# A change to a kernel

A Trainium2 kernel in raw Bass. Each change is traced through the code before it is run; then its result is given, and at the end why.

## The inputs

From the reference program:

~~~python
kernel_name = 'mk_xattn_ffn_d2_seqx_r4_843b65'
~~~

The reference program's inputs, by name, type and shape:

~~~text
x: float32 [2, 512, 256]
ctx_1024: float32 [2, 1024, 256]
fside_Bx16xSxS2_0: float32 [2, 16, 512, 1024]
fside_SxS2_0: float32 [512, 1024]
mask_1x1xSxS2_bk1: bool [1, 1, 512, 1024]
mask_BxS2_bf0: bool [2, 1024]
L0_xattn_Wq: float32 [256, 256]
L0_xattn_bq: float32 [256]
L0_xattn_Wk: float32 [256, 256]
L0_xattn_bk: float32 [256]
L0_xattn_Wv: float32 [256, 256]
L0_xattn_bv: float32 [256]
L0_xattn_Wo: float32 [256, 256]
L0_xattn_bo: float32 [256]
L0_ffn_router_w: float32 [256, 8]
L0_ffn_w0_kernel: float32 [8, 256, 1368]
L0_ffn_w1_kernel: float32 [8, 256, 1368]
L0_ffn_wo_kernel: float32 [8, 1368, 256]
L1_xattn_Wq: float32 [256, 256]
L1_xattn_bq: float32 [256]
L1_xattn_Wk: float32 [256, 256]
L1_xattn_bk: float32 [256]
L1_xattn_Wv: float32 [256, 256]
L1_xattn_bv: float32 [256]
L1_xattn_Wo: float32 [256, 256]
L1_xattn_bo: float32 [256]
L1_ffn_conf_w: float32 [8, 256]
L1_ffn_conf_b: float32 [8]
L1_ffn_gate_w: float32 [8, 1024, 256]
L1_ffn_up_w: float32 [8, 1024, 256]
L1_ffn_down_w: float32 [8, 256, 1024]
L1_ffn_wealth: float32 [8]
~~~

## The kernel

This version passes the check below. Parts that the changes do not touch are left out, as marked.

~~~python
from contextlib import ExitStack, contextmanager
import concourse.bass as bass
from concourse import mybir
F32 = mybir.dt.float32
BF16 = mybir.dt.bfloat16
U8 = mybir.dt.uint8
U32 = mybir.dt.uint32
I32 = mybir.dt.int32
ALU = mybir.AluOpType
ACT = mybir.ActivationFunctionType
AX = mybir.AxisListType
P = 128
B, SQ, SK, D = 2, 512, 1024, 256
NH, DH = 16, 16
TOK = B * SQ
NT = TOK // P
# ... lines 17 to 19 left out
HG = 4
NG = NH // HG
E0, H0, CAP = 8, 1368, 32
# ... lines 23 to 38 left out
class Prog:
    def __init__(self, nc, t):
        self.nc, self.t, self.sems = nc, t, []
    def sem(self, name):
        s = self.nc.alloc_semaphore(name=name)
        self.sems.append(s)
        return s
# ... lines 46 to 54 left out
    def sb(self, ctx, name, shape, dt):
        return ctx.enter_context(self.nc.sbuf_tensor(name, shape, dt))
    def banks(self, ctx, name, n):
        return ctx.enter_context(self.nc.psum_tensor(name, [P, n, 512], F32))
def identities(pr, pool, zero, done):
    nc = pr.nc
    nc.gpsimd.memset(pr.ident[:], 0.0).then_inc(zero, 1)
# ... lines 62 to 64 left out
    nc.gpsimd.affine_select(out=pr.ident[:], in_=pr.ident[:], compare_op=ALU.not_equal, fill=1.0,
# ... lines 66 to 69 left out
    nc.gpsimd.tensor_copy(pr.ident_bf[:], pr.ident[:]).then_inc(done, 1)
    for p in range(3):
        blk = slice(32 * p, 32 * p + 32)
        pool.wait_ge(done, 3 + p)
        nc.gpsimd.tensor_copy(pr.ident3[blk], pr.ident[blk, blk]).then_inc(done, 1)
# ... lines 75 to 77 left out
class RowPass:
    def __init__(self, pr, c, l, m, tag):
        self.pr, self.l, self.m = pr, l, m
        self.junk = pr.sb(c, f"junk{tag}", [P, 2, 512], F32)
        self.ps = pr.banks(c, f"s_ps{tag}", 2)
        self.ready, self.done = pr.sem(f"s_ready{tag}"), pr.sem(f"mx_done{tag}")
        self.step = pr.sem(f"row_step{tag}")
    def scores(self, pe, jobs):
        for u, j in jobs:
            i, b = divmod(u, B)
            h, half, qt = j // 8, j % 8 // 4, j % 4
            pe.wait_ge(self.done, u * 32 + j + 1)
            pe.matmul(self.ps[:, j % 2], stack(self.pr.Q[b], MROW, i % 2, h, slice(qt * P, (qt + 1) * P)),
                      stack(self.pr.K[b], MROW, i % 2, h, slice(half * 512, (half + 1) * 512)),
                      start=True, stop=True).then_inc(self.ready, 1)
    def maxima(self, dve, jobs):
        mx = self.m.mx
        for u, j in jobs:
# ... lines 96 to 103 left out
            self.pr.nc.vector.tensor_tensor_reduce(out=self.junk[:, j % 2], in0=self.ps[:, j % 2],
                                                   in1=self.m.bias_rows[:, qt, half * 512:(half + 1) * 512],
                                                   scale=1.0, scalar=first, op0=ALU.add, op1=ALU.max,
                                                   accum_out=mx[:, b, h, qt, half:half + 1]).then_inc(self.done, 1)
def row_plan(before):
    after = [(u, j) for u in range(1, NU) for j in range(32)]
    plan = {(-1, 0): after[:before]}
    at = before
    for u in range(NU):
        for kt in range(KT):
# ... lines 114 to 116 left out
            plan[u, kt] = after[at:n]
            at = max(at, n)
# ... lines 119 to 121 left out
class RowRing:
    BANKS = 3
    def __init__(self, pr, c, l, m, first, plan):
        self.pr, self.l, self.m, self.first = pr, l, m, first
        self.junk = pr.sb(c, f"junk{l}", [P, self.BANKS, 512], F32)
        self.ps = pr.banks(c, f"s_ps{l}", self.BANKS)
# ... lines 128 to 151 left out
    def scores(self, pe, jobs):
        for u, j in jobs:
            i, b = divmod(u, B)
            h, half, qt = j // 8, j % 8 // 4, j % 4
            self.free(pe, "job", u, j)
            pe.matmul(self.ps[:, self.bank("job", u, j)],
                      stack(self.pr.Q[b], MROW, i % 2, h, slice(qt * P, (qt + 1) * P)),
                      stack(self.pr.K[b], MROW, i % 2, h, slice(half * 512, (half + 1) * 512)),
                      start=True, stop=True).then_inc(self.ready, 1)
    def maxima(self, dve, jobs):
        mx = self.m.mx
        for u, j in jobs:
# ... lines 164 to 170 left out
            self.pr.nc.vector.tensor_tensor_reduce(out=self.junk[:, self.bank("job", u, j)],
                                                   in0=self.ps[:, self.bank("job", u, j)],
                                                   in1=self.m.bias_rows[:, qt, half * 512:(half + 1) * 512],
                                                   scale=1.0, scalar=first, op0=ALU.add, op1=ALU.max,
# ... lines 175 to 191 left out
    def write(self, act, u, c2):
        i, b = divmod(u, B)
# ... lines 194 to 215 left out
        self.pr, self.m = pr, m
# ... lines 217 to 236 left out
def opening(pr, m):
    nc, t = pr.nc, pr.t
    with pr.stage() as c:
# ... lines 240 to 258 left out
        kq_ps = pr.banks(c, "kq_ps", 3)
        v_ps = pr.banks(c, "v_ps", 2)
        row = RowPass(pr, c, 0, m, "_first")
# ... lines 262 to 268 left out
        s_stats, s_mv, s_var, s_root = (pr.sem(f"an0_{x}") for x in ("stats", "mv_done", "var_done", "root_done"))
# ... lines 270 to 291 left out
        with nc.Block() as block:
# ... lines 293 to 356 left out
            def _(pool):
# ... lines 358 to 377 left out
                g.iota(pr.place[:], pattern=[[1, CAP]], base=0, channel_multiplier=0,
# ... lines 379 to 392 left out
            def _(pe):
# ... lines 394 to 413 left out
                def turn(half):
                    for j in range(2):
# ... lines 416 to 418 left out
                        for i in range(2):
                            for k in range(DT):
                                mm = pe.transpose(v_ps[:, j, (k * 2 + i) * P:(k * 2 + i + 1) * P],
                                                  pr.y[:, 4 * half + 2 * j + i, k * P:(k + 1) * P], pr.ident[:])
# ... lines 423 to 433 left out
                for n in range(24):
                    pe.transpose(kq_ps[:, 2, 0:P], pr.ident[:], pr.ident[:])
# ... lines 436 to 464 left out
            def _(act):
# ... lines 466 to 468 left out
                for i in range(4):
                    cols = slice(i * 512, (i + 1) * 512)
                    act.dma_start(ctxT[:, :, cols],
                                  t["ctxT"][:, cols].rearrange("(t p) n -> p t n", p=P)).then_inc(ctx_in[i], 16)
                def deviation(half):
                    act.wait_ge(s_var, half + 1)
                    h = slice(half * NT // 2, (half + 1) * NT // 2)
# ... lines 476 to 533 left out
            def _(dve):
                v = nc.vector
                def statistics(half):
                    h = slice(half * NT // 2, (half + 1) * NT // 2)
                    dve.wait_ge(x_in[half], 16)
                    for i in range(half * NT // 2, (half + 1) * NT // 2):
                        v.bn_stats(pr.stats[:, i], pr.x[:, i]).then_inc(s_stats, 1)
                    for i in range(half * NT // 2, (half + 1) * NT // 2):
                        dve.wait_ge(s_stats, i + 1)
                        v.bn_aggr(mv[:, i], pr.stats[:, i]).then_inc(s_mv, 1)
                    dve.wait_ge(s_mv, (half + 1) * NT // 2)
                    v.tensor_scalar(var[:, h], mv[:, h, 1], EPS, None, ALU.add).then_inc(s_var, 1)
                def scale(half):
                    h = slice(half * NT // 2, (half + 1) * NT // 2)
# ... lines 548 to 554 left out
                    v.tensor_scalar(root[:, h], root[:, h], -0.5, 1.5, ALU.mult, ALU.add).then_inc(s_rstd, 1)
# ... lines 556 to 562 left out
                def remainder(n):
# ... lines 564 to 566 left out
                    v.scalar_tensor_tensor(out=rest[:, n % 3], in0=kq_ps[:, n % 3], scalar=bias(n), in1=part(n, 0),
                                           op0=ALU.add, op1=ALU.subtract).then_inc(rest_done, 1)
                def value_out(n):
                    dve.wait_ge(v_ready, n + 1)
                    v.tensor_tensor(m.vals[:, n], v_ps[:, n % 2, 0:D], bv[:], ALU.add).then_inc(v_done, 1)
# ... lines 572 to 593 left out
class NormSteps:
    def __init__(self, pr, c, tag):
        self.pr, self.tag = pr, tag
# ... lines 597 to 603 left out
    def vector(self, dve):
        nc, pr = self.pr.nc, self.pr
        for i in range(NT):
            nc.vector.bn_aggr(self.mv[:, i], pr.stats[:, i]).then_inc(self.s_mv, 1)
# ... lines 608 to 614 left out
        nc.vector.tensor_scalar(self.root[:], self.root[:], -0.5, 1.5, ALU.mult, ALU.add).then_inc(self.s_rstd, 1)
# ... lines 616 to 621 left out
    def pool(self, pool):
        pool.wait_ge(self.s_mv, NT)
        self.pr.nc.gpsimd.tensor_scalar(self.var[:], self.mv[:, :, 1], EPS, None, ALU.add).then_inc(self.s_var, 1)
    def tensor(self, pe, ps, use=None):
        for j in range(NT // 2):
# ... lines 627 to 629 left out
            for i in range(2):
                for k in range(DT):
                    mm = pe.transpose(ps[:, j % 2, (k * 2 + i) * P:(k * 2 + i + 1) * P],
                                      self.pr.y[:, 2 * j + i, k * P:(k + 1) * P], self.pr.ident[:])
# ... lines 634 to 652 left out
def bias_in(eng, dst, src, done):
    for i in range(2):
        at = slice(i * HG * DH, (i + 1) * HG * DH)
        eng.dma_start(dst[at], src[at].rearrange("(h d) t -> d h t", h=HG)).then_inc(done, 16)
# ... lines 657 to 670 left out
def keys_out(pr, sp, l, parts, done, i, b):
    dst = scratch(pr, "k_scr", l, i, b, SK)
    at = i % 2 * HG * DH
    for p in range(3):
        sp.dma_start(dst[:, p], parts[at:at + HG * DH, p, i // 2, b * SK:(b + 1) * SK]).then_inc(done[i][b], 16)
def queries_out(pr, sp, l, m, i, b):
    dst = scratch(pr, "q_scr", l, i, b, SQ)
    at = i % 2 * HG * DH
    for p in range(3):
        sp.dma_start(dst[:, p], m.q_parts[at:at + HG * DH, p, i // 2, b * SQ:(b + 1) * SQ]).then_inc(m.q_out[i][b], 16)
class Queries:
# ... lines 682 to 684 left out
        self.pr, self.m, self.tps, self.qps = pr, m, tps, qps
# ... lines 686 to 697 left out
    def part(self, n, p):
        dt, ch = divmod(n, self.CH)
# ... lines 700 to 707 left out
        pr, m, t = self.pr, self.m, self.pr.t
# ... lines 709 to 733 left out
    def tensor(self, pe):
        self.norm.tensor(pe, self.tps)
        pe.wait_ge(self.wq_done, 1)
        for n in range(self.NQ):
            dt, ch = divmod(n, self.CH)
# ... lines 739 to 785 left out
def attend(pr, l, m):
    nc, t = pr.nc, pr.t
    with pr.stage() as c:
# ... lines 789 to 792 left out
        row = RowRing(pr, c, l, m, 1 - l, plan)
        st_ps = pr.banks(c, f"st_ps{l}", 4)
        o_ps = pr.banks(c, f"o_ps{l}", 1)
# ... lines 796 to 806 left out
        with nc.Block() as block:
            @block.sync
            def _(sp):
# ... lines 810 to 824 left out
                for u in range(2 * B, NU):
                    sp.wait_ge(st_ready, (u - 3) * 16)
                    passed(sp, sp_step)
                    stacks(*divmod(u, B))
# ... lines 829 to 834 left out
            def _(pool):
# ... lines 836 to 861 left out
                if l == 1:
                    ask.pool(pool)
                    row.fill(pool)
                    def add_bias(n):
                        pool.wait_ge(v_read, 4 * n + 4)
                        nc.gpsimd.tensor_tensor(m.vals[:, 4 * n:4 * n + 4], m.vals[:, 4 * n:4 * n + 4],
                                                m.bv[:].unsqueeze(1).broadcast_to([P, 4, D]),
                                                ALU.add).then_inc(v_sum, 1)
# ... lines 870 to 879 left out
                for u in range(NU):
                    if u + 1 < NU:
                        i, b = divmod(u + 1, B)
# ... lines 883 to 888 left out
                nc.gpsimd.tensor_tensor(pr.x[:], pr.x[:], m.bo[:].unsqueeze(1).broadcast_to([P, NT, D]),
                                        ALU.add).then_inc(x_bias, 1)
                pool.wait_ge(x_bias, 1)
            @block.tensor
            def _(pe):
                pe.sem_inc(pv_done, 2)
                def head_scores(u, kt, h):
                    i, b = divmod(u, B)
                    if h % 2 == 0:
                        pe.wait_ge(exp_done, u * 16 + kt * 2 + h // 2 + 1)
                        if kt == 0:
                            row.written(pe, u, h // 2)
                    pe.matmul(st_ps[:, h], stack(K[b], ROWS, i % 2, h, slice(kt * P, (kt + 1) * P)),
                              stack(Q[b], ROWS, i % 2, h, slice(0, SQ)), start=True, stop=False)
                def head_bias(kt, h):
                    if l == 0:
                        mm = pe.matmul(st_ps[:, h], pr.ident_bf[:], m.bias_hi[:, kt], start=False, stop=True)
                    else:
                        for j in range(4):
                            mm = pe.matmul(st_ps[32 * j:32 * j + 32, h], pr.ident3[:], m.bias3[:, j, kt],
                                           start=False, stop=True)
                    if h % 2:
                        mm.then_inc(st_ready, 1)
                def weigh(u, kt):
                    pe.wait_ge(exp_done, u * 16 + 2 * kt + 4)
                    if kt == 0:
                        pe.wait_ge(evac_done, u + 2)
                        pe.wait_ge(v_copied, u + 1)
                    for h in range(HG):
                        mm = pe.matmul(o_ps[32 * h:32 * h + 32, 0], V[u % B][:, kt, h], prob[:, kt % 2, h],
                                       start=(kt == 0), stop=(kt == KT - 1))
                    mm.then_inc(pv_done, 1)
                def value(n):
                    if n >= 4:
                        pe.wait_ge(v_read, n - 3)
                    else:
                        pe.wait_ge(ask.hi_done, n + 1)
                    for k in range(DT):
                        mm = pe.matmul(st_ps[:, n % 4, 0:D], m.ctx[:, k, n * P:(n + 1) * P], m.wv[:, k],
                                       start=(k == 0), stop=(k == DT - 1))
                    mm.then_inc(v_ready, 1)
                def stay_warm(n):
# ... lines 931 to 936 stand in the diff
                if l == 0:
                    pe.sem_inc(row.ready, 32 + len(plan[-1, 0]))
                    pe.wait_ge(load[1], 16 * N_DMA)
                else:
                    pe.wait_ge(m.pad_in, 16 * B)
                    pe.wait_ge(m.ctx_in, 48)
                    for n in range(B * KT):
                        row.scores(pe, [(0, 2 * n), (0, 2 * n + 1)])
                        value(n)
                        if n == 12:
                            row.turn(pe, 0, 0)
                    stay_warm(4)
                    row.turn(pe, 0, 1)
                    pe.wait_ge(load[1], 16 * N_DMA)
                    pe.wait_ge(m.bias3_in, 48)
                    pe.wait_ge(v_read, B * KT)
                def step(u, kt):
                    jobs = plan[u, kt]
                    for v, j in jobs:
                        if j == 0:
                            pe.wait_ge(load[v % B], (v // B + 1) * (16 * N_DMA))
                    if l == 0:
                        head_scores(u, kt, 0)
                        head_bias(kt, 0)
                        head_scores(u, kt, 1)
                        head_bias(kt, 1)
                        row.scores(pe, jobs[:1])
                        head_scores(u, kt, 2)
                        head_bias(kt, 2)
                        row.scores(pe, jobs[1:2])
                        head_scores(u, kt, 3)
                        head_bias(kt, 3)
                        row.scores(pe, jobs[2:3])
                    else:
                        head_scores(u, kt, 0)
                        row.scores(pe, jobs[:1])
                        head_scores(u, kt, 1)
                        head_scores(u, kt, 2)
                        row.scores(pe, jobs[1:2])
                        head_scores(u, kt, 3)
                        row.scores(pe, jobs[2:3])
# ... lines 978 to 981 left out
                    if kt or u:
                        weigh(*divmod(u * KT + kt - 1, KT))
# ... lines 984 to 989 left out
            def _(act):
# ... lines 991 to 1002 left out
                def evacuate(u):
                    i, b = divmod(u, B)
# ... lines 1005 to 1030 left out
def project(pr, c, l, m):
    nc = pr.nc
    sums = pr.sb(c, f"sums{l}", [P, 2, NH], F32)
# ... lines 1034 to 1036 left out
    o_ps = pr.banks(c, f"o_tok_ps{l}", 3)
    t_ps = pr.banks(c, f"o_T_ps{l}", 2)
    y_ps = pr.banks(c, f"y_ps{l}", 2)
    o_ready, sum_done, rec_done, o_done = (pr.sem(f"{x}{l}") for x in ("o_ready", "sum_done", "rec_done", "o_done"))
    t_ready, t_done, y_ready, x_done = (pr.sem(f"{x}{l}") for x in ("t_ready", "t_done", "y_ready", "x_done"))
    with nc.Block() as block:
        @block.tensor
        def _(pe):
            def to_tokens(i):
                b, q = divmod(i, QT)
                if i >= 3:
                    pe.wait_ge(o_done, i - 2)
                for g in range(NG):
                    mm = pe.transpose(o_ps[:, i % 3, g * P:(g + 1) * P], m.out[:, g, b, q * P:(q + 1) * P], pr.ident[:])
                mm.then_inc(o_ready, 1)
            def back(i):
# ... lines 1053 to 1055 left out
                for k in range(DT):
                    mm = pe.transpose(t_ps[:, i % 2, k * P:(k + 1) * P], o[:, i % 2, k * P:(k + 1) * P], pr.ident[:])
                mm.then_inc(t_ready, 1)
            def output(i):
# ... lines 1060 to 1062 left out
                for k in range(DT):
                    mm = pe.matmul(y_ps[:, i % 2, 0:D], oT[:, i % 2, k], m.wo[:, k], start=(k == 0), stop=(k == DT - 1))
                mm.then_inc(y_ready, 1)
# ... lines 1066 to 1076 left out
        def _(act):
            for i in range(NT):
                act.wait_ge(t_ready, i + 1)
                if i >= 2:
                    act.wait_ge(y_ready, i - 1)
# ... lines 1082 to 1084 left out
        def _(dve):
            def add(i):
                dve.wait_ge(y_ready, i + 1)
                nc.vector.tensor_tensor(pr.x[:, i], pr.x[:, i], y_ps[:, i % 2, 0:D], ALU.add).then_inc(x_done, 1)
                if i >= 1:
                    statistics(i - 1)
            def statistics(i):
                dve.wait_ge(x_done, i + 1)
                nc.vector.bn_stats(pr.stats[:, i], pr.x[:, i])
            for i in range(NT):
                heads = o_ps[:, i % 3].rearrange("p (h r) -> p h r", h=NH)
                dve.wait_ge(o_ready, i + 1)
                nc.vector.tensor_scalar(sums[:, i % 2], heads[:, :, DH], 1e-30 if l == 0 else 0.0, None,
                                        ALU.max).then_inc(sum_done, 1)
                dve.wait_ge(sum_done, i + 1)
                nc.vector.reciprocal(rec[:, i % 2], sums[:, i % 2]).then_inc(rec_done, 1)
# ... lines 1101 to 1106 left out
                if i >= 2:
                    add(i - 2)
            add(NT - 2)
            add(NT - 1)
            statistics(NT - 1)
def attention_memory(pr, c, l):
    m = Mem()
    m.vals = pr.sb(c, f"vals_all{l}", [P, B * KT, D], F32)
    m.bias_rows = pr.sb(c, f"bias_rows{l}", [P, QT, SK], F32 if l else BF16)
    m.mx = pr.sb(c, f"mx{l}", [P, 2, HG, QT, 2], F32)
    m.mneg = pr.sb(c, f"mneg{l}", [P, 2, 2 * QT], F32)
    m.mrest = pr.sb(c, f"mrest{l}", [P, 2, 2 * QT], F32)
    m.mpart = pr.sb(c, f"mpart{l}", [P, 2, 2 * QT, 4], BF16)
    m.q_out = [[pr.sem(f"q_out{l}{i}{b}") for b in range(B)] for i in range(NG)]
    if l == 0:
        m.bias_hi = pr.sb(c, "bias_hi", [P, KT, SQ], BF16)
    else:
        m.bias3 = pr.sb(c, "bias3", [3 * 32, 4, KT, SQ], BF16)
    m.wo = pr.sb(c, f"wo{l}", [P, DT, D], F32)
    m.bo = pr.sb(c, f"bo{l}", [P, D], F32)
    m.wo_in = pr.sem(f"wo_in{l}")
    if l == 1:
        m.warm = pr.sb(c, "exp_warm", [P, 8], F32)
        m.wv = pr.sb(c, "wv1", [P, DT, D], F32)
        m.bv = pr.sb(c, "bv1", [P, D], F32)
        m.pad_in, m.ctx_in, m.rows_in, m.bias3_in = (pr.sem(x) for x in ("pad_row_in", "ctx1_in", "rows_in", "bias3_in"))
    return m
def attention_layer(pr, l):
    with pr.stage() as c:
        m = attention_memory(pr, c, l)
        if l == 0:
            opening(pr, m)
            m.out = pr.sb(c, "o_all0", [P, NG, B, SQ], F32)
        else:
            m.q_parts = pr.sb(c, "q_parts1", [P, 3, DT, TOK], BF16)
            m.out = pr.sb(c, "o_all1", [P, NG, B, SQ], F32)
            m.ctx = m.out[:].rearrange("p g b q -> p (g b q)").rearrange("p (t n) -> p t n", t=DT)
        attend(pr, l, m)
        project(pr, c, l, m)
def moe_capacity(pr):
    nc, t = pr.nc, pr.t
    HJ = [(j * P, min(P, H0 - j * P)) for j in range((H0 + P - 1) // P)]
    NJ = len(HJ)
    with pr.stage() as c:
        w0 = [pr.sb(c, f"w0_{s}", [P, DT, H0], F32) for s in range(2)]
        w1 = [pr.sb(c, f"w1_{s}", [P, DT, H0], F32) for s in range(2)]
# ... lines 1153 to 1158 stand in the diff
            sp.dma_start(w1[s][:], t["w1"][e].rearrange("(t p) h -> p t h", p=P)).then_inc(w_in[s], 16)
            full = (NJ - 1) * P
            sp.dma_start(w2[s][:, 0:NJ - 1], t["w2"][e, 0:full].rearrange("(j p) m -> p j m", p=P)).then_inc(w_in[s], 16)
            sp.dma_start(w2[s][0:H0 - full, NJ - 1], t["w2"][e, full:H0]).then_inc(w_in[s], 16)
        with pr.stage() as c1:
            norm = NormSteps(pr, c1, "fn0")
            rw = pr.sb(c1, "router", [P, DT, E0], F32)
            g3 = lambda name: pr.sb(c1, name, [P, NT, E0], F32)
            g2 = lambda name: pr.sb(c1, name, [P, NT], F32)
            raw, tmp, only, rest = g3("raw"), g3("gate_tmp"), g3("gate_only"), g3("gate_rest")
            first, second, amount = g3("first"), g3("second"), [g3("amount0"), g3("amount1")]
            top, low, gate, where = g2("top"), g2("low"), [g2("gate0"), g2("gate1")], g2("where")
            spot = [pr.sb(c1, f"spot{k}", [P, NT, CAP], F32) for k in range(2)]
            comb = pr.sb(c1, "comb", [P, NT, E0, CAP], F32)
            disp = pr.sb(c1, "disp", [P, NT, E0, CAP], F32)
# ... lines 1174 to 1179 stand in the diff
            prod_done, comb_done, disp_done, ct_ready, ct_done, d_ready, d_done = (
                pr.sem(x) for x in ("amount_done", "comb_done", "disp_done", "ct_ready", "ct_done", "d_ready", "d_done"))
            with nc.Block() as block:
                @block.sync
                def _(sp):
                    sp.dma_start(rw[:], t["router"].rearrange("(t p) e -> p t e", p=P)).then_inc(r_in, 16)
                    load_weights(sp, 0, 0)
                    load_weights(sp, 1, 1)
                @block.gpsimd
                def _(pool):
                    norm.pool(pool)
                @block.tensor
                def _(pe):
                    def logits(j):
                        pe.wait_ge(r_in, 16)
                        pe.wait_ge(norm.s_yT, j + 1)
                        for g in (2 * j, 2 * j + 1):
                            for k in range(DT):
                                mm = pe.matmul(rps[:, 0, g * E0:(g + 1) * E0], pr.yT[:, k, g * P:(g + 1) * P], rw[:, k],
                                               start=(k == 0), stop=(k == DT - 1))
                        mm.then_inc(l_ready, 1)
                    norm.tensor(pe, tps, logits)
                    pe.wait_ge(m1_done, 1)
                    pe.matmul(rps[:, 1, 0:NT * E0], pr.lower[:], first[:].rearrange("p g e -> p (g e)"),
                              start=True, stop=True).then_inc(p1_ready, 1)
                    pe.wait_ge(m1k_done, 1)
                    pe.matmul(rps[:, 2, 0:NT * E0], pr.lower[:], second[:].rearrange("p g e -> p (g e)"),
                              start=True, stop=False)
                    pe.matmul(rps[:, 2, 0:NT * E0], pr.ones[:], first[:].rearrange("p g e -> p (g e)"),
                              start=False, stop=True).then_inc(p2_ready, 1)
                    for g in range(NT):
                        pe.wait_ge(disp_done, g + 1)
                        if g >= 2:
                            pe.wait_ge(d_done, g - 1)
                        for k in range(DT):
                            mm = pe.matmul(dps[:, g % 2, k * 256:(k + 1) * 256], pr.y[:, g, k * P:(k + 1) * P],
                                           disp[:, g].rearrange("p e c -> p (e c)"), start=True, stop=True)
                        mm.then_inc(d_ready, 1)
                    for j in range(NT // 2):
                        if j >= 2:
                            pe.wait_ge(ct_done, j - 1)
                        for i in range(2):
                            for h in range(2):
                                mm = pe.transpose(tps[:, j % 2, (h * 2 + i) * P:(h * 2 + i + 1) * P],
# ... lines 1224 to 1229 stand in the diff
                    act.wait_ge(x_sub, 1)
                    nc.scalar.activation(raw[:], raw[:], ACT.Exp).then_inc(x_exp, 1)
                    for g in range(NT):
                        act.wait_ge(d_ready, g + 1)
                        nc.scalar.activation(ein[:, :, :, g * CAP:(g + 1) * CAP],
                                             dps[:, g % 2].rearrange("p (k e c) -> p k e c", k=DT, e=E0),
                                             ACT.Copy).then_inc(d_done, 1)
                    act.wait_ge(d_done, NT)
                @block.vector
                def _(dve):
                    v = nc.vector
                    count = [0]
                    def link(ins):
                        count[0] += 1
                        ins.then_inc(g_step, 1)
                        dve.wait_ge(g_step, count[0])
                    over_e = lambda a: a.unsqueeze(2).broadcast_to([P, NT, E0])
                    order = pr.desc[:].unsqueeze(1).broadcast_to([P, NT, E0])
                    def best(src, one_hot):
                        link(v.tensor_reduce(top[:], src[:], AX.X, ALU.max))
                        link(v.tensor_tensor(tmp[:], src[:], over_e(top[:]), ALU.is_equal))
                        link(v.tensor_tensor(tmp[:], tmp[:], order, ALU.mult))
                        link(v.tensor_reduce(low[:], tmp[:], AX.X, ALU.max))
                        link(v.tensor_tensor(one_hot[:], order, over_e(low[:]), ALU.is_equal))
                    def keep(k, one_hot, counted):
                        link(v.tensor_scalar(tmp[:], counted, float(CAP), None, ALU.is_lt))
                        link(v.tensor_tensor(one_hot[:], one_hot[:], tmp[:], ALU.mult))
                        if k == 0:
                            v.tensor_copy(where[:], top[:]).then_inc(m1k_done, 1)
                        link(v.tensor_tensor(tmp[:], one_hot[:], counted, ALU.mult))
                        link(v.tensor_reduce(where[:], tmp[:], AX.X, ALU.add))
                        link(v.tensor_tensor(amount[k][:], one_hot[:], over_e(gate[k][:]), ALU.mult))
                        link(v.tensor_tensor(spot[k][:], pr.place[:].unsqueeze(1).broadcast_to([P, NT, CAP]),
                                             where[:].unsqueeze(2).broadcast_to([P, NT, CAP]), ALU.is_equal))
                    norm.vector(dve)
                    dve.wait_ge(l_ready, NT // 2)
                    logits = rps[:, 0, 0:NT * E0].rearrange("p (g e) -> p g e", g=NT)
                    link(v.tensor_reduce(top[:], logits, AX.X, ALU.max))
                    v.tensor_tensor(raw[:], logits, over_e(top[:]), ALU.subtract).then_inc(x_sub, 1)
                    dve.wait_ge(x_exp, 1)
                    link(v.tensor_reduce(low[:], raw[:], AX.X, ALU.add))
                    link(v.reciprocal(low[:], low[:]))
                    link(v.tensor_tensor(raw[:], raw[:], over_e(low[:]), ALU.mult))
                    best(raw, first)
                    link(v.tensor_copy(gate[0][:], top[:]))
                    v.tensor_scalar(only[:], first[:], -1.0, 1.0, ALU.mult, ALU.add).then_inc(m1_done, 1)
                    dve.wait_ge(m1_done, 1)
                    link(v.tensor_tensor(rest[:], raw[:], only[:], ALU.mult))
                    best(rest, second)
                    link(v.tensor_copy(gate[1][:], top[:]))
                    dve.wait_ge(p1_ready, 1)
                    keep(0, first, rps[:, 1, 0:NT * E0].rearrange("p (g e) -> p g e", g=NT))
                    dve.wait_ge(p2_ready, 1)
                    keep(1, second, rps[:, 2, 0:NT * E0].rearrange("p (g e) -> p g e", g=NT))
                    for g in range(NT + 2):
                        if g < NT:
                            for k, dst in enumerate((comb, disp)):
                                v.tensor_tensor(dst[:, g], amount[k][:, g].unsqueeze(2).broadcast_to([P, E0, CAP]),
                                                spot[k][:, g].unsqueeze(1).broadcast_to([P, E0, CAP]),
                                                ALU.mult).then_inc(prod_done, 1)
                        if 1 <= g <= NT:
                            dve.wait_ge(prod_done, 2 * g)
                            v.tensor_tensor(comb[:, g - 1], comb[:, g - 1], disp[:, g - 1], ALU.add).then_inc(comb_done, 1)
                        if g >= 2:
                            dve.wait_ge(comb_done, g - 1)
                            v.tensor_scalar(disp[:, g - 2], comb[:, g - 2], 0.0, None, ALU.not_equal).then_inc(disp_done, 1)
                    for j in range(NT // 2):
# ... lines 1297 to 1320 stand in the diff
                for b in range(B):
                    k_stack(pr, sp, 1, 0, b)
                with sp.Fori(1, E0 // 2) as i:
                    for s in range(2):
                        sp.wait_ge(e_ready, i * 2 + s - 1)
# ... lines 1326 to 1337 stand in the diff
                    for s in range(2):
                        e = i * 2 + s
                        pe.wait_ge(w_in[s], i * 64 + 64)
                        for j, (h0, hn) in enumerate(HJ):
                            if j >= 4:
                                pe.wait_ge(hid_done, e * NJ + j - 3)
                            for w, off in ((w0[s], 0), (w1[s], 256)):
                                for k in range(DT):
                                    mm = pe.matmul(h_ps[0:hn, j % 4, off:off + 256], w[:, k, h0:h0 + hn],
                                                   ein[:, k, bass.ds(e, 1)],
                                                   start=(k == 0), stop=(k == DT - 1))
                            mm.then_inc(h_ready, 1)
                        pe.wait_ge(e_copied, e + 1)
                        for r in range(2):
                            for j, (h0, hn) in enumerate(HJ):
                                if r == 0:
                                    pe.wait_ge(hid_done, e * NJ + j + 1)
# ... lines 1355 to 1368 stand in the diff
                    for s in range(2):
                        e = i * 2 + s
                        for j, (h0, hn) in enumerate(HJ):
                            act.wait_ge(h_ready, e * NJ + j + 1)
                            if j >= 4:
                                act.wait_ge(hid_done, e * NJ + j - 3)
                            nc.scalar.activation(act_out[0:hn, j % 4], h_ps[0:hn, j % 4, 0:256],
                                                 ACT.Gelu_apprx_tanh).then_inc(gelu_done, 1)
            @block.vector
            def _(dve):
                nc.vector.memset(eout[:, :, :, 0:1], 0.0).then_inc(e_copied, 2)
                with dve.Fori(0, E0 // 2) as i:
                    for s in range(2):
                        e = i * 2 + s
                        for j, (h0, hn) in enumerate(HJ):
                            dve.wait_ge(gelu_done, e * NJ + j + 1)
                            nc.vector.tensor_tensor(hid[0:hn, j], act_out[0:hn, j % 4], h_ps[0:hn, j % 4, 256:512],
                                                    ALU.mult).then_inc(hid_done, 1)
# ... lines 1387 to 1397 stand in the diff
        wg = pr.sb(c, "wg", [P, NS, DT, I1], F32)
        wu = pr.sb(c, "wu", [P, NS, DT, I1], F32)
        wd = pr.sb(c, "wd", [P, NS, I1 // P, D], F32)
        rows = pr.sb(c, "row_token", [P, TILES], U32)
        dest = pr.sb(c, "row_dest", [P, TILES], U32)
        place = pr.sb(c, "share_place", [P, TILES], U32)
        share = pr.sb(c, "share", [P, NT, 2], F32)
        x_saved, share_done, share_out = pr.sem("x_saved"), pr.sem("share_done"), pr.sem("share_out")
        shares = t["e_scr"].rearrange("e r m -> (e r m)")[0:2 * TOK]
        table = pr.sb(c, "expert_table", [P, TILES], I32)
        w_in = [pr.sem(f"w1_in{s}") for s in range(NS)]
        def load_gate(sp, e, s):
            sp.dma_start(wg[:, s], t["gateT"][e].rearrange("(t p) i -> p t i", p=P)).then_inc(w_in[s], 16)
        def load_others(sp, e, s):
            sp.dma_start(wu[:, s], t["upT"][e].rearrange("(t p) i -> p t i", p=P)).then_inc(w_in[s], 16)
            sp.dma_start(wd[:, s], t["downT"][e].rearrange("(t p) d -> p t d", p=P)).then_inc(w_in[s], 16)
        norm = NormSteps(pr, c, "fn1")
        cw = pr.sb(c, "conf_w", [P, DT, E1], F32)
        cb = pr.sb(c, "conf_b", [P, E1], F32)
        wealth = pr.sb(c, "wealth", [P, E1], F32)
        g3 = lambda name: pr.sb(c, name, [P, NT, E1], F32)
        g2 = lambda name: pr.sb(c, name, [P, NT], F32)
        g1 = lambda name: pr.sb(c, name, [P, E1], F32)
        bids, tmp, rank, rest = g3("bids"), g3("bid_tmp"), g3("rank"), g3("bid_rest")
        chosen = pr.sb(c, "chosen", [P, NT + 1, E1], BF16)
        lower_bf = pr.sb(c, "lower_bf", [P, P], BF16)
        ones_bf = pr.sb(c, "ones_bf", [P, P], BF16)
        below = pr.sb(c, "below", [P, E1, E1], F32)
        sooner = pr.sb(c, "sooner", [P, E1, E1], F32)
        both = lambda name: pr.sb(c, name, [P, 2, NT, E1], F32)
        one, pick = both("one_hot"), both("pick")
        top, low = [g2("bid0"), g2("bid1")], g2("bid_low")
        k2 = lambda name: pr.sb(c, name, [P, 2, NT], F32)
        full, slot_f, spot = (k2(x) for x in ("full_steps", "slot_f", "spot_in"))
        parts, start, end = g1("parts"), g1("start"), g1("end")
        high, low_t = g2("token_high"), g2("token_low")
        part_line = pr.sb(c, "part_line", [P, TOK // P], F32)
        fills = pr.sb(c, "fills", [P, E1, TOK // P], F32)
        past = pr.sb(c, "past", [P, TILES, 7], F32)
        line = pr.sb(c, "line", [P, P], F32)
        expert = pr.sb(c, "expert_of", [P, TILES], F32)
        token_f = pr.sb(c, "token_f", [P, 3, TILES], F32)
# ... lines 1440 to 1456 left out
        gu_ps = pr.banks(c, "gu_ps", 4)
        xt_ps = pr.banks(c, "xt_ps", 1)
        y_ps = pr.banks(c, "y2_ps", 1)
        tps, lps, rps, ips = gu_ps[:, 0:2], gu_ps[:, 2], gu_ps[:, 3], y_ps[:, 0]
# ... lines 1461 to 1464 left out
        y_ready, y_copied, x_done, x_out = (pr.sem(x) for x in ("y2_ready", "y2_copied", "x2_done", "x_out"))
# ... lines 1466 to 1470 left out
        with nc.Block() as block:
            @block.sync
            def _(sp):
# ... lines 1474 to 1483 left out
                for T in range(1, TILES):
                    e = sp.value_load(table[0:1, T:T + 1], min_val=0, max_val=E1 - 1)
                    if T >= NS:
                        sp.wait_ge(y_ready, T - NS + 1)
# ... lines 1488 to 1493 left out
                for n in range(2):
                    at = slice(n * TOK // 2, (n + 1) * TOK // 2)
                    sp.dma_start(t["out"][at], t["row_scr"][at]).then_inc(x_out, 16)
                sp.wait_ge(x_out, 16 * 2)
            @block.gpsimd
            def _(pool):
# ... lines 1500 to 1537 left out
                def deliver(T):
# ... lines 1539 to 1543 left out
                    pool.indirect_dma_start(out=t["row_scr"][0:TOK + P],
                                            out_offset=bass.IndirectOffsetOnAxis(ap=dest[:, T:T + 1], axis=0),
                                            in_=y_row[:, T % 2], in_offset=None, bounds_check=TOK + P - 1,
                                            compute_op=ALU.add).then_inc(y_sent[T % 2], 16)
# ... lines 1548 to 1558 left out
            def _(pe):
# ... lines 1560 to 1567 left out
                def stay_warm(n):
                    for _ in range(n):
                        pe.transpose(xt_ps[:, 0, 0:P], pr.ident[:], pr.ident[:])
                stay_warm(14)
# ... lines 1572 to 1575 left out
                pe.matmul(rps[:, 0:(NT + 1) * E1], lower_bf[:], flat, start=True, stop=False)
                for far in range(1, NT + 1):
                    mm = pe.matmul(rps[:, far * E1:(NT + 1) * E1], ones_bf[:], flat[:, 0:(NT + 1 - far) * E1],
# ... lines 1579 to 1590 left out
                stay_warm(20)
                def turn_x(T):
                    pe.wait_ge(xg_in[T % 2], T // 2 * 16 + 16)
                    for k in range(DT):
                        mm = pe.transpose(xt_ps[:, 0, k * P:(k + 1) * P], xg[:, T % 2, k * P:(k + 1) * P], pr.ident[:])
# ... lines 1596 to 1603 left out
                def down(T, h):
# ... lines 1605 to 1607 left out
                    for j in range(4):
                        mm = pe.matmul(y_ps[:, 0, 0:D], prod[:, h, j * P:(j + 1) * P],
                                       wd[:, T % NS, 4 * h + j],
                                       start=(h == 0 and j == 0), stop=(h == 1 and j == 3))
                    if h == 1:
                        mm.then_inc(y_ready, 1)
# ... lines 1614 to 1634 left out
            def _(act):
# ... lines 1636 to 1643 left out
                for k in range(2):
                    mine = slice(k * NT, (k + 1) * NT)
# ... lines 1646 to 1654 left out
            def _(dve):
# ... lines 1656 to 1671 left out
                v.tensor_tensor(bids[:], lps[:, 0:NT * E1].rearrange("p (g e) -> p g e", g=NT), by_e(cb[:]),
                                ALU.add).then_inc(z_done, 1)
# ... lines 1674 to 1676 left out
                link(v.tensor_scalar(tmp[:], one[:, 0], -1.0, 1.0, ALU.mult, ALU.add))
                link(v.tensor_tensor(rest[:], bids[:], tmp[:], ALU.mult))
                link(v.scalar_tensor_tensor(out=rest[:], in0=one[:, 0], scalar=-BIG, in1=rest[:],
                                            op0=ALU.mult, op1=ALU.add))
                best(rest, top[1], one[:, 1])
                dve.wait_ge(fill_done, 5)
                v.tensor_tensor(chosen[:, 0:NT], one[:, 0], one[:, 1], ALU.add).then_inc(c_done, 1)
# ... lines 1684 to 1686 left out
                count = rps[:, NT * E1:(NT + 1) * E1]
                link(v.tensor_tensor(fills[:], count.unsqueeze(2).broadcast_to([P, E1, TOK // P]),
                                     part_line[:].unsqueeze(1).broadcast_to([P, E1, TOK // P]), ALU.is_gt))
                link(v.tensor_reduce(parts[:], fills[:], AX.X, ALU.add))
                link(v.tensor_scalar(parts[:], parts[:], 1.0, None, ALU.max))
                link(v.tensor_tensor(below[:], sooner[:], parts[:].unsqueeze(1).broadcast_to([P, E1, E1]), ALU.mult))
                link(v.tensor_reduce(start[:], below[:], AX.X, ALU.add))
                link(v.scalar_tensor_tensor(out=rank[:], in0=by_e(start[:]), scalar=float(P),
                                            in1=rps[:, 0:NT * E1].rearrange("p (g e) -> p g e", g=NT),
                                            op0=ALU.mult, op1=ALU.add))
                link(v.tensor_tensor(pick[:], one[:], rank[:].unsqueeze(1).broadcast_to([P, 2, NT, E1]), ALU.mult))
                link(v.tensor_reduce(slot_f[:], pick[:], AX.X, ALU.add))
                link(v.tensor_scalar(full[:], slot_f[:], 1.0 / P, 0.5 / P - 0.5, ALU.mult, ALU.add))
                link(v.tensor_scalar(full[:], full[:], ROUND, ROUND, ALU.add, ALU.subtract))
                v.scalar_tensor_tensor(out=spot[:], in0=full[:], scalar=-float(P), in1=slot_f[:],
                                       op0=ALU.mult, op1=ALU.add).then_inc(spot_done, 1)
# ... lines 1703 to 1715 left out
                link(v.tensor_tensor(end[:], start[:], parts[:], ALU.add))
                link(v.tensor_tensor(past[:], end[:, 0:7].unsqueeze(1).broadcast_to([P, TILES, 7]),
                                     line[:, 0:TILES].unsqueeze(2).broadcast_to([P, TILES, 7]), ALU.is_le))
                link(v.tensor_reduce(expert[:], past[:], AX.X, ALU.add))
# ... lines 1720 to 1723 left out
                v.scalar_tensor_tensor(out=rows[:], in0=ips[:, 0:TILES], scalar=float(P),
                                       in1=token_f[:, 0], op0=ALU.mult, op1=ALU.add).then_inc(rows_done, 1)
                dve.wait_ge(exp_done, 1)
                link(v.tensor_scalar(top[0][:], low[:], 1.0, None, ALU.add))
                link(v.reciprocal(share[:, :, 0], top[0][:]))
                v.tensor_tensor(share[:, :, 1], low[:], share[:, :, 0], ALU.mult).then_inc(share_done, 1)
                v.scalar_tensor_tensor(out=token_f[:, 1], in0=ips[:, 0:TILES], scalar=float(P),
                                       in1=token_f[:, 0], op0=ALU.mult, op1=ALU.add)
                link(v.tensor_scalar(token_f[:, 2], rank_of, 0.0, None, ALU.is_equal))
                link(v.scalar_tensor_tensor(out=dest[:], in0=token_f[:, 2], scalar=dump[:],
                                            in1=token_f[:, 1], op0=ALU.mult, op1=ALU.add))
                link(v.scalar_tensor_tensor(out=token_f[:, 2], in0=token_f[:, 1], scalar=2.0, in1=rank_of,
                                            op0=ALU.mult, op1=ALU.add))
                v.tensor_scalar(place[:], token_f[:, 2], -1.0, 0.0, ALU.add, ALU.max).then_inc(dest_done, 1)
# ... lines 1738 to 1746 left out
                for T in range(TILES):
# ... lines 1748 to 1751 left out
                    dve.wait_ge(y_ready, T + 1)
# ... lines 1753 to 1755 left out
                    nc.vector.tensor_scalar(y_row[:, T % 2], y_ps[:, 0, 0:D], row_share[:, T % 2], None,
                                            ALU.mult).then_inc(y_copied, 1)
def main_program(nc, t):
    with ExitStack() as ctx:
        pr = Prog(nc, t)
        pr.x = pr.sb(ctx, "x_tok", [P, NT, D], F32)
        pr.y = pr.sb(ctx, "y_tok", [P, NT, D], F32)
        pr.stats = pr.sb(ctx, "x_stats", [P, NT, 6], F32)
        pr.yT = pr.sb(ctx, "y_T", [P, DT, TOK], F32)
        pr.ident = pr.sb(ctx, "ident", [P, P], F32)
        pr.ident_bf = pr.sb(ctx, "ident_bf", [P, P], BF16)
        pr.ident3 = pr.sb(ctx, "ident3", [3 * 32, 32], BF16)
        pr.load = [[pr.sem(f"kq_in{l}{b}") for b in range(B)] for l in range(2)]
        pr.lower = pr.sb(ctx, "lower", [P, P], F32)
        pr.ones = pr.sb(ctx, "ones", [P, P], F32)
        pr.desc = pr.sb(ctx, "desc", [P, 8], F32)
        pr.place = pr.sb(ctx, "place", [P, CAP], F32)
# ... lines 1773 to 1807 left out
SCRATCH = {
# ... lines 1809 to 1814 left out
    "e_scr": ([E0, NT * CAP, D], F32),
# ... lines 1816 to 1829 left out
~~~

## The check

Each version is built for the chip and then run in the instruction-level simulator with its race detector on. The run must end, and the outputs must be finite and agree with the reference within bounds. A version can fail by a data race, a semaphore race, a deadlock, NaN or inf, wrong values, a read of memory that it has not written, or a refusal by the build. The simulator fills memory that was never written with NaN and refuses most reads of bytes that still belong to an earlier tile.

## Change 1, to the kernel above

~~~diff
--- before.py
+++ after.py
@@ -931,6 +931,7 @@
                     for _ in range(n):
                         pe.matmul(o_ps[:, 0, 0:D], pr.ident[:], pr.yT[:, 0, 0:D], start=True, stop=True)
                 if l == 1:
+                    stay_warm(8)
                     ask.tensor(pe)
                     stay_warm(12)
                 pe.wait_ge(load[0], 16 * N_DMA)
@@ -1153,6 +1154,7 @@
         w2 = [pr.sb(c, f"w2_{s}", [P, NJ, D], F32) for s in range(2)]
         ein = pr.sb(c, "expert_in", [P, DT, E0, NT * CAP], F32)
         combT = pr.sb(c, "comb_T", [P, 2, TOK], F32)
+        comb_last = pr.sb(c, "comb_last", [P, 2, P], F32)
         w_in = [pr.sem(f"w_in{s}") for s in range(2)]
         def load_weights(sp, e, s):
             sp.dma_start(w0[s][:], t["w0"][e].rearrange("(t p) h -> p t h", p=P)).then_inc(w_in[s], 16)
@@ -1174,6 +1176,7 @@
             tps = pr.banks(c1, "ftr_ps", 2)
             rps = pr.banks(c1, "router_ps", 3)
             dps = pr.banks(c1, "disp_ps", 2)
+            last_ready = pr.sem("last_ready")
             r_in, l_ready, x_sub, x_exp = pr.sem("r_in"), pr.sem("l_ready"), pr.sem("x_sub"), pr.sem("x_exp")
             g_step, m1_done, p1_ready, m1k_done, p2_ready = (
                 pr.sem(x) for x in ("g_step", "m1_done", "p1_ready", "m1k_done", "p2_ready"))
@@ -1224,6 +1227,11 @@
                                                   comb[:, 2 * j + i, 4 * h:4 * h + 4].rearrange("p e c -> p (e c)"),
                                                   pr.ident[:])
                         mm.then_inc(ct_ready, 1)
+                    for g in range(NT):
+                        r, at = divmod(g, 4)
+                        mm = pe.matmul(rps[CAP * at:CAP * at + CAP, 0, r * P:(r + 1) * P], comb[:, g, E0 - 1], pr.ident[:],
+                                       start=True, stop=True)
+                    mm.then_inc(last_ready, 1)
                 @block.scalar
                 def _(act):
                     norm.scalar(act, tps)
@@ -1297,24 +1305,25 @@
                         dve.wait_ge(ct_ready, j + 1)
                         v.tensor_copy(combT[:, :, 2 * j * P:2 * (j + 1) * P],
                                       tps[:, j % 2].rearrange("p (h n) -> p h n", h=2)).then_inc(ct_done, 1)
-                    dve.wait_ge(ct_done, NT // 2)
+                    dve.wait_ge(last_ready, 1)
+                    v.tensor_copy(comb_last[:], rps[:, 0, 0:2 * P].rearrange("p (r n) -> p r n", r=2)).then_inc(ct_done, 1)
+                    dve.wait_ge(ct_done, NT // 2 + 1)
         hid = pr.sb(c, "hid", [P, NJ, NT * CAP], F32)
         act_out = pr.sb(c, "gelu_out", [P, 4, NT * CAP], F32)
         eout = pr.sb(c, "expert_out", [P, E0, 2, D], F32)
         ec = [pr.y, pr.yT[:].rearrange("p t n -> p (t n)").rearrange("p (g m) -> p g m", g=NT)]
         h_ps = pr.banks(c, "h_ps", 4)
         e_ps = pr.banks(c, "e_ps", 2)
-        y_ps = pr.banks(c, "moe_y_ps", 2)
         h_ready, gelu_done, hid_done, e_ready = (pr.sem(x) for x in ("h_ready", "gelu_done", "hid_done", "e_ready"))
         e_copied, ec_in, y_ready, y_done = (pr.sem(x) for x in ("e_copied", "ec_in", "my_ready", "my_done"))
-        e_out = [pr.sem("e_out_first"), pr.sem("e_out_last")]
+        e_out = pr.sem("e_out")
         with nc.Block() as block:
             @block.sync
             def _(sp):
                 def results_out(e):
                     sp.wait_ge(e_copied, e + 3)
                     sp.dma_start(t["e_scr"][e].rearrange("(r p) m -> p r m", p=P),
-                                 eout[:, e]).then_inc(e_out[e // (E0 - 1)], 16)
+                                 eout[:, e]).then_inc(e_out, 16)
                 def results_in(e):
                     sp.dma_start(ec[e // 4][CAP * (e % 4):CAP * (e % 4 + 1)],
                                  t["e_scr"][e].rearrange("(g c) m -> c g m", c=CAP)).then_inc(ec_in, 16)
@@ -1326,12 +1335,9 @@
                         load_weights(sp, i * 2 + s, s)
                 for e in range(E0 - 1):
                     results_out(e)
-                sp.wait_ge(e_out[0], 16 * (E0 - 1))
+                sp.wait_ge(e_out, 16 * (E0 - 1))
                 for e in range(E0 - 1):
                     results_in(e)
-                results_out(E0 - 1)
-                sp.wait_ge(e_out[1], 16)
-                results_in(E0 - 1)
             @block.tensor
             def _(pe):
                 with pe.Fori(0, E0 // 2) as i:
@@ -1355,14 +1361,19 @@
                                 mm = pe.matmul(e_ps[:, s, r * 256:(r + 1) * 256], hid[0:hn, j, r * P:(r + 1) * P],
                                                w2[s][0:hn, j], start=(j == 0), stop=(j == NJ - 1))
                         mm.then_inc(e_ready, 1)
-                pe.wait_ge(ec_in, 16 * E0)
-                for g in range(NT):
-                    if g >= 2:
-                        pe.wait_ge(y_done, g - 1)
-                    for h in range(2):
-                        mm = pe.matmul(y_ps[:, g % 2, 0:D], combT[:, h, g * P:(g + 1) * P], ec[h][:, g],
-                                       start=(h == 0), stop=(h == 1))
-                    mm.then_inc(y_ready, 1)
+                pe.wait_ge(ec_in, 16 * (E0 - 1))
+                for r in range(2):
+                    for g in range(4 * r, 4 * r + 4):
+                        out = h_ps[:, g // 2, g % 2 * D:(g % 2 + 1) * D]
+                        pe.matmul(out, combT[:, 0, g * P:(g + 1) * P], ec[0][:, g], start=(g % 2 == 0), stop=False)
+                        pe.matmul(out, combT[0:3 * CAP, 1, g * P:(g + 1) * P], ec[1][0:3 * CAP, g], start=False, stop=False)
+                    pe.wait_ge(e_copied, E0 + 2)
+                    for g in range(4 * r, 4 * r + 4):
+                        own = slice(CAP * (g % 4), CAP * (g % 4) + CAP)
+                        mm = pe.matmul(h_ps[:, g // 2, g % 2 * D:(g % 2 + 1) * D], comb_last[own, r],
+                                       eout[own, E0 - 1, r], start=False, stop=True)
+                        if g % 2:
+                            mm.then_inc(y_ready, 1)
             @block.scalar
             def _(act):
                 with act.Fori(0, E0 // 2) as i:
@@ -1387,11 +1398,14 @@
                         dve.wait_ge(e_ready, e + 1)
                         nc.vector.tensor_copy(eout[:, bass.ds(e, 1)].rearrange("p o r m -> p (o r m)"),
                                               e_ps[:, s]).then_inc(e_copied, 1)
-                for g in range(NT):
-                    dve.wait_ge(y_ready, g + 1)
-                    nc.vector.tensor_tensor(pr.x[:, g], pr.x[:, g], y_ps[:, g % 2, 0:D], ALU.add).then_inc(y_done, 1)
-                    dve.wait_ge(y_done, g + 1)
-                    nc.vector.bn_stats(pr.stats[:, g], pr.x[:, g])
+                for j in range(NT // 2):
+                    two = pr.x[:, 2 * j:2 * j + 2]
+                    dve.wait_ge(y_ready, j + 1)
+                    nc.vector.tensor_tensor(two, two, h_ps[:, j].rearrange("p (i m) -> p i m", i=2),
+                                            ALU.add).then_inc(y_done, 1)
+                    dve.wait_ge(y_done, j + 1)
+                    for g in (2 * j, 2 * j + 1):
+                        nc.vector.bn_stats(pr.stats[:, g], pr.x[:, g])
 def moe_top2(pr):
     nc, t = pr.nc, pr.t
     with pr.stage() as c:
~~~

### Trace

1. The diff, in order.
- `stay_warm(8)` is added on PE before `ask.tensor(pe)` for l == 1. It touches `o_ps` bank 0, `pr.ident` and `pr.yT`.
- `comb_last` [P,2,P] F32 is new, 1 KiB per partition.
- Semaphore `last_ready` is new.
- Eight PE matmuls write `rps` bank 0, then increment `last_ready`.
- DVE copies `rps` bank 0 to `comb_last`, and the final `ct_done` wait becomes 5.
- `y_ps` is gone, and `e_out` becomes one semaphore. Expert 7 no longer goes through DRAM.
- The PE tail is rewritten onto `h_ps`, and the DVE tail takes tokens in pairs.

2. `stay_warm(8)`: who wrote `pr.yT[:, 0, 0:D]`, and who overwrites it? In `moe_capacity` the norm filled `pr.yT`, then `results_in(4..6)` overwrote partitions 0-95 as `ec[1]`. PE waits `ec_in` at 112, which is all seven DMAs at 16 each. Partitions 96-127 keep the norm's values, so every byte is written and finite. The next writer of yT evacuates the transposes that PE issues later in `norm.tensor`. Matmuls start and complete in program order (the Trainium skill's TensorE page), so that evacuation follows the reads. Its exact ScalarE wait is in lines left out. The banks behind `tps` and `qps` are also left out; any PE write there by `ask` is later on the same queue.

3. New matmuls into `rps`. For g = 0, `r, at` = 0, 0: output `rps[0:32, 0, 0:128]`, lhsT `comb[:, 0, 7]` [128,32], rhs ident [128,128]. For g = 3 the output is partitions 96-127, columns 0-127. For g = 4 it is partitions 0-31, columns 128-255. For g = 7 it is partitions 96-127, columns 128-255. Every element of `rps[:, 0, 0:256]` is written. Each matmul has `start=True` and stands alone, so a later clear of the bits in its quadrant harms no sum. Column tiles 0/32/64/96 are legal.

4. Does PE overwrite `rps` bank 0 while DVE still reads the logits? DVE's subtract raises `x_sub`, ScalarE answers with `x_exp`, and DVE waits for it long before `disp_done`. PE has passed `disp_done` 8. The same wait covers `comb`: each disp instruction follows `dve.wait_ge(comb_done, g - 1)`.

5. The copy waits for `last_ready` 1, raised by the eighth matmul, and in-order completion covers the other seven. Shapes are [128,2,128] on both sides. `ct_done` gets 4 + 1 = 5 and the wait is for 5. PE's waits on it reach 2 at j = 3. PE needs nothing from DVE to raise `last_ready`, so there is no cycle. Both accesses are to banks other than `tps`.

6. Space. The growth is 1 KiB of SBUF and the full total cannot be formed from printed lines. PSUM after c1 is 4 + 2 = 6 banks, down from 8.

7. Sync queue. `results_out(e)` runs for e = 0..6 and waits `e_copied` e + 3, since the memset gave 2. `e_out` collects 7 * 16 = 112 and the wait is for 112, the whole total. Only then do the seven `results_in` issue, so no partial DMA count can pass. `ec_in` totals 112, which matches PE's wait. The removed eighth transfer has no remaining waiter.

8. Tail: are the `h_ps` banks free? For e = 7, PE waits `hid_done` up to 77 + 11 = 88 at r == 0. DVE's multiply raises that after `gelu_done`, so both the gelu read and the DVE read of all banks are finished.

9. Indices. Expert 7's row g*32 + c sits in `eout[32*(g%4)+c, 7, g//4]`. `comb_last[32*(g%4)+c, g//4, n]` holds comb[n, g, 7, c]. For g = 5: own = 32..63 and r = 1 in both. The other operand, `combT[0:96, 1, ...]` with `ec[1][0:96, g]`, covers experts 4, 5 and 6. The expert-7 rows of ec[1] are excluded. The mathematics is right.

10. Written bits. Bank 0: g = 0's first matmul starts and clears the bank's bits, then writes columns 0-255. Its second accumulates. g = 1 begins with `start=False` on columns 256-511, whose bits are clear, so it overwrites and then accumulates. The late matmuls for g = 0 and 1 use `start=False` on set bits. Banks 1, 2 and 3 repeat this. The skill's PSUM page gives this as a working idiom with disjoint columns.

11. `pe.wait_ge(e_copied, E0 + 2)` asks for 10, and 2 + 8 = 10 is reached only by e = 7's copy, so `eout[own, 7, r]` is written.

12. The late matmuls as hardware tiles. For g = 0 the contraction is partitions 0-31, for g = 1 partitions 32-63, for g = 2 64-95, for g = 3 96-127. These are four row tiles of one tiling mode, each with 128 output partitions. Do neighbours share a bank? `g // 2` gives banks 0, 0, 1, 1 and then 2, 2, 3, 3. So g = 0 (row tile 0) and g = 1 (row tile 32) write bank 0 in all four quadrants, back to back, with only `then_inc` after the second. No wait or other-bank matmul stands between them. The TensorE page says small-K matmuls in distinct row groups run concurrently, starting about 4 ns apart. The PSUM page says different row tiles may not access the same bank at once, that software must synchronize them, and that this raises PSUM_COLLISION at 4 or more fp32 columns. Here it is 256 columns each. Disjoint columns do not help, because the unit is bank and quadrant. Nothing printed closes this: queue order still leaves the two writes overlapping.

13. Is the same true elsewhere? The step-3 matmuls use K = 128 with differing column tiles, which is allowed. The K = 96 matmuls from partition 0 are not another 32-row tile. The g = 1 to g = 2 change of row tile also changes bank. The offending pairs are (0,1), (2,3), (4,5) and (6,7).

14. DVE tail. `y_ready` 1 comes from g = 1 and 2 from g = 3; DVE reads bank j after j + 1. Pair shapes are [128,2,256]. `y_done` is waited before `bn_stats`. DVE reads bank 0 while PE is in bank 1, which is fine.

15. Weighing. Counts, indices, initialization and written bits all close. Step 12 stands: unsynchronized writes from different row tiles into one PSUM bank, present on every run once `e_copied` reaches 10. The forecast is a PSUM bank conflict reported as a data race. The doubt is whether the race detector models row-tile concurrency or treats the PE queue as ordered.

Verdict before the run: it fails with a data race (chance of passing: 45 in 100).

### Result

The version failed with a data race.

~~~text
PsumBankConflict: PSUM bank conflict (core 0): PE WRITE(h_ps) and the earlier PE WRITE(h_ps) both use PSUM bank 0, partitions 0-31, and nothing orders them: the earlier instruction is PE instruction #1940 and engine PE is only synchronized with PE instructions through #1931. PSUM collision: two Tensor Engine matmuls from different row tiles (stationary operands at SBUF partitions 0 and 32, tiling mode 32x128) write the same PSUM bank quadrant (partitions 0-127 and 0-127) without ordering. The PE array runs different row tiles of one tiling mode concurrently; on trn2 this is NRT error 1004 (PSUM_COLLISION) at 4 or more fp32 columns per matmul and silently wrong sums at 1-2 columns.
Prior Instruction I-4940 :  PE Matmult wait:S[e_copied]>=10 out=[dt.float32@h_ps_set:[[2048, 128], [1, 256]]] in=[dt.float32@expert_out_set+3584:[[4096, 32], [1, 256]], dt.float32@comb_last_set:[[256, 32], [1, 128]]] start_tensor_calc=False stop_tensor_calc=True tile_size=(32, 128) tile_position=(0, 0) 
Current Instruction I-4941 :  PE Matmult out=[dt.float32@h_ps_set+256:[[2048, 128], [1, 256]]] in=[dt.float32@expert_out_set+134656:[[4096, 32], [1, 256]], dt.float32@comb_last_set+8192:[[256, 32], [1, 128]]] start_tensor_calc=False stop_tensor_calc=True tile_size=(32, 128) tile_position=(32, 0)  update:S[my_ready]++1
~~~

## Why change 1 failed

Another version passed the same check. Against the failing version:

~~~diff
--- before.py
+++ after.py
@@ -1314,6 +1314,8 @@
         ec = [pr.y, pr.yT[:].rearrange("p t n -> p (t n)").rearrange("p (g m) -> p g m", g=NT)]
         h_ps = pr.banks(c, "h_ps", 4)
         e_ps = pr.banks(c, "e_ps", 2)
+        y_ps = pr.banks(c, "moe_y_ps", 2)
+        sums = [h_ps[:, 0:2, 0:D], h_ps[:, 2:4, 0:D], y_ps[:, :, 0:D], e_ps[:, :, 0:D]]
         h_ready, gelu_done, hid_done, e_ready = (pr.sem(x) for x in ("h_ready", "gelu_done", "hid_done", "e_ready"))
         e_copied, ec_in, y_ready, y_done = (pr.sem(x) for x in ("e_copied", "ec_in", "my_ready", "my_done"))
         e_out = pr.sem("e_out")
@@ -1364,13 +1366,14 @@
                 pe.wait_ge(ec_in, 16 * (E0 - 1))
                 for r in range(2):
                     for g in range(4 * r, 4 * r + 4):
-                        out = h_ps[:, g // 2, g % 2 * D:(g % 2 + 1) * D]
-                        pe.matmul(out, combT[:, 0, g * P:(g + 1) * P], ec[0][:, g], start=(g % 2 == 0), stop=False)
-                        pe.matmul(out, combT[0:3 * CAP, 1, g * P:(g + 1) * P], ec[1][0:3 * CAP, g], start=False, stop=False)
+                        if g == 6:
+                            pe.wait_ge(e_copied, E0 + 2)
+                        pe.matmul(sums[g // 2][:, g % 2], combT[:, 0, g * P:(g + 1) * P], ec[0][:, g], start=True, stop=False)
+                        pe.matmul(sums[g // 2][:, g % 2], combT[0:3 * CAP, 1, g * P:(g + 1) * P], ec[1][0:3 * CAP, g], start=False, stop=False)
                     pe.wait_ge(e_copied, E0 + 2)
                     for g in range(4 * r, 4 * r + 4):
                         own = slice(CAP * (g % 4), CAP * (g % 4) + CAP)
-                        mm = pe.matmul(h_ps[:, g // 2, g % 2 * D:(g % 2 + 1) * D], comb_last[own, r],
+                        mm = pe.matmul(sums[g // 2][:, g % 2], comb_last[own, r],
                                        eout[own, E0 - 1, r], start=False, stop=True)
                         if g % 2:
                             mm.then_inc(y_ready, 1)
@@ -1401,8 +1404,7 @@
                 for j in range(NT // 2):
                     two = pr.x[:, 2 * j:2 * j + 2]
                     dve.wait_ge(y_ready, j + 1)
-                    nc.vector.tensor_tensor(two, two, h_ps[:, j].rearrange("p (i m) -> p i m", i=2),
-                                            ALU.add).then_inc(y_done, 1)
+                    nc.vector.tensor_tensor(two, two, sums[j], ALU.add).then_inc(y_done, 1)
                     dve.wait_ge(y_done, j + 1)
                     for g in (2 * j, 2 * j + 1):
                         nc.vector.bn_stats(pr.stats[:, g], pr.x[:, g])
~~~

The late matmuls for expert 7 contract only the 32 rows `own`. For g = 0 that is partitions 0-31 and for g = 1 partitions 32-63, so they are row tiles 0 and 32, as the message's `tile_position=(0, 0)` and `(32, 0)` show. Both write `h_ps[:, g // 2, ...]`, which is bank 0 for g = 0 and 1. They use columns 0-255 and 256-511, over all 128 partitions. I-4940 carries the `e_copied` wait, I-4941 follows it directly, and nothing waits for I-4940's completion.

The deciding rule comes from the skill's PSUM page and the message: different row tiles of one tiling mode run concurrently and may not write one bank and quadrant together. Disjoint columns do not help.

The repair's `sums` gives each g its own bank: `h_ps` 0-3 for g = 0-3, `y_ps` 0-1 for g = 4, 5, and `e_ps` 0-1 for g = 6, 7. `sums[g // 2][:, g % 2]` never puts two row tiles in one bank. `start=True` now belongs to every g, because each bank is its own. The reused `e_ps` is already protected from DVE's last copy by the `e_copied` wait at r = 0, so the wait at `g == 6` adds nothing. The DVE line reads `sums[j]` to match. This cures the fault.

A chip would be harmed: at 256 fp32 columns the page gives error 1004 (not run on a chip here).

The trace in hindsight. The forecast was right. Step 12 decided it: neighbouring row tiles, one bank, no wait between them. The message names exactly its pair (0,1); the pairs (2,3), (4,5) and (6,7) of step 13 follow from the same lines but were not reached. Step 5 has false words. Step 5 says "PE needs nothing from DVE to raise `last_ready`", but PE's transposes for j = 2 and 3 first wait for `ct_done` 1 and 2, which DVE raises; there is still no cycle, since those copies stand before DVE's `last_ready` wait. Step 2 rests partly on left-out lines, the ScalarE waits and the order of the layers. The result settles step 15's doubt: the detector does treat row tiles on the PE queue as unordered.

To carry over. When a change splits a contraction into 32-row slices at different start partitions, list the PSUM bank of each output and check that no two different row tiles of one tiling mode write the same bank and quadrant without a wait or an explicit drain between them, even at disjoint columns.
